# A change to a kernel

A Trainium2 kernel in raw Bass for eight cores. Each change is traced through the code before it is run; then its result is given, and at the end why.

## The inputs

The reference program's inputs, by name, type and shape, before any split over the cores:

~~~text
L0_attn_x: float32 [4, 4096, 1024]
L0_attn_qW: float32 [4, 256, 256]
L0_attn_qb: float32 [4, 256]
L0_attn_kW: float32 [4, 256, 256]
L0_attn_kb: float32 [4, 256]
L0_attn_vW: float32 [4, 256, 256]
L0_attn_vb: float32 [4, 256]
L0_attn_oW: float32 [4, 256, 256]
L0_attn_ob: float32 [4, 256]
L0_attn_J: float32 [1024]
L0_ffn_weight: float32 [1024, 1024]
L0_ffn_bias: float32 [1024]
L1_attn_Wq: float32 [1024, 1024]
L1_attn_bq: float32 [1024]
L1_attn_Wk: float32 [1024, 128]
L1_attn_bk: float32 [128]
L1_attn_Wv: float32 [1024, 128]
L1_attn_bv: float32 [128]
L1_attn_Wo: float32 [1024, 1024]
L1_attn_bo: float32 [1024]
L1_ffn_W_r: float32 [1024, 1024]
L1_ffn_W_k: float32 [1024, 1024]
L1_ffn_W_v: float32 [1024, 1024]
L1_ffn_mu_r: float32 [1024]
L1_ffn_mu_k: float32 [1024]
~~~

## The kernel

This version passes the check below. Parts that the changes do not touch are left out, as marked.

~~~python
import numpy as np
import ml_dtypes
import contextlib
import concourse.bass as bass
import concourse.mybir as mybir
from concourse.bass_utils import run_bass_kernel_spmd
F32 = mybir.dt.float32
BF16 = mybir.dt.bfloat16
F32R = mybir.dt.float32r
I32 = mybir.dt.int32
AF = mybir.ActivationFunctionType
ALU = mybir.AluOpType
AX = mybir.AxisListType
MAGIC = float(np.float32(1.5 * 2 ** 23))
D = 1024
SEQ = 4096
SPAN = 2176
NSL = SPAN // 128
QUAT_TAB = {
    (0, 0): (0, 1), (0, 1): (1, -1), (0, 2): (2, -1), (0, 3): (3, -1),
    (1, 0): (1, 1), (1, 1): (0, 1), (1, 2): (3, -1), (1, 3): (2, 1),
    (2, 0): (2, 1), (2, 1): (3, 1), (2, 2): (0, 1), (2, 3): (1, -1),
    (3, 0): (3, 1), (3, 1): (2, -1), (3, 2): (1, 1), (3, 3): (0, 1),
}
BIAS_SGN = np.array([[1, -1, -1, -1], [1, 1, 1, -1], [1, -1, 1, 1], [1, 1, -1, 1]],
                    np.float32)
TILES = [(2048, 128), (0, 512), (512, 512), (1024, 512), (1536, 512)]
NT = len(TILES)
STEPS = [(T, c, hh, s) for T, (a, w) in enumerate(TILES) for c in range(8) for hh in (0, 1)
         for s in range(16 * w // 512)]
NST = len(STEPS)
SPP = [32 * w // 512 for a, w in TILES]
BASE = [sum(8 * SPP[t] for t in range(T)) for T in range(NT + 1)]
HSP = [16 * w // 512 for a, w in TILES]
HEADS = [(T, c, hh) for T in range(NT) for c in range(8) for hh in (0, 1)]
HBASE = [BASE[T] + (2 * c + hh) * HSP[T] for T, c, hh in HEADS]
RING = 6
VS = 66 * 16
def q_tile(i):
    return (i + 1) % NT
def a_units():
    out = []
    for i in range(8):
        out += [("k", i, 0), ("k", i, 1), ("v", i, 0), ("v", i, 1)]
        if i < NT:
            out += [("q", i, 0), ("q", i, 1)]
    return out
def b_plan():
    plan = {e: {} for e in ("pe", "dve", "act", "pool", "sp")}
    def put(e, it, *what):
        plan[e].setdefault(it, []).append(what)
    def phase(T, p):
        return BASE[T] + 16 * p
    def half(at, name, T, j, nh):
        ic = 0
        for p, n in ((1, 1), (2, 1), (3, 1), (4, 1), (5, 2), (6, 2)):
            put("pe", at + 5 + 2 * p, name, T, j, nh, ic, ic + n)
            ic += n
        put("dve", at + 18, "z1" if name == "o" else "z2", T, j, nh)
    def first(T, R, j, p):
        put("pool", phase(R, p) + 1, "xb", T, j)
        for nh in range(2):
            half(phase(R, p + nh), "o", T, j, nh)
        put("dve", phase(R, p + 1) + 18.5, "st1", T, j)
        put("act", phase(R, p + 2) + 6, "r1", T, j)
        put("dve", phase(R, p + 2) + 9, "n1", T, j)
    def quantised(T, j, a, b):
        put("dve", a, "qa", T, j)
        put("dve", b, "qb", T, j)
        put("sp", b + 4, "t", T, j)
        if T != "w":
            put("pool", b + 6, "xf", T, j)
    def second(T, R, j, p, st, r, n, y):
        for nh in range(2):
            half(phase(R, p + nh), "f", T, j, nh)
        put("dve", st, "st2", T, j)
        put("act", r, "r2", T, j)
        put("dve", n, "n2", T, j)
        put("sp", y, "y2", T, j)
    for k in range(8):
        a = (20, 44)[k] if k < 2 else phase(1, k - 2) + 5
        quantised("w", k, a, a + 0.5)
        put("sp", a - 60 if k > 3 else 0, "fw", k)
    put("sp", phase(1, 6), "fwst")
    for nh in range(2):
        put("sp", phase(1, 6) + 1 + nh, "wld", 0, "o", nh)
        put("sp", phase(1, 8 + nh) + 19, "wld", 0, "f", nh)
        put("sp", phase(1, 12 + nh) + 19, "wld", 1, "o", nh)
    put("sp", phase(1, 3), "xld", 0, 0)
    first(0, 1, 0, 8)
    quantised(0, 0, phase(1, 10) + 10, phase(1, 11) + 6)
    second(0, 1, 0, 12, phase(1, 13) + 18.5, phase(1, 14) + 6, phase(1, 14) + 9, phase(1, 14) + 12)
    for j in range(4):
        put("sp", phase(1, 14) + 13 if j == 0 else phase(1, 8) + j, "xld", 1, j)
    for R in range(2, NT):
        T = R - 1
        for j in range(4):
            first(T, R, j, 2 * j)
            quantised(T, j, phase(R, 2 * j + 5) + 6, phase(R, 2 * j + 6) + 6)
            at = phase(R, 10 + 2 * j)
            end = R == NT - 1 and j == 3
            second(T, R, j, 8 + 2 * j, phase(R, 9 + 2 * j) + 18.5, *((at + 3, at + 5, at + 6) if end else
                                                                      (at + 6, at + 9, at + 12)))
            put("sp", at + (7 if end else 16), "xld", R, j)
        for nh in range(2):
            put("sp", phase(R, 6 + nh) + 19, "wld", T, "f", nh)
            put("sp", phase(R, 14 + nh) + 19, "wld", R, "o", nh)
    L = NT - 1
    B = BASE[L]
    put("pool", B + 100, "w1qkv")
    put("sp", B + 220, "x2", 4)
    for i in range(2):
        put("sp", B + 230, "x2", i)
    E = NST + 8
    put("sp", E, "wld", L, "f")
    put("sp", E + 1, "x2", 2)
    put("pool", E + 1, "wk")
    put("pool", E + 24, "w1o")
    put("pool", E + 75, "wr")
    def prep(i, at):
        for n, e in enumerate(at):
            put("pe", e, "pre", *i, n)
            put("dve" if n == 1 else "act", e + 0.5, "prev", *i, n)
    def last(j, o, z1, n1, q, z2, n2):
        put("pool", NST - 8 + 2 * j, "xb", L, j)
        for i in range(8):
            put("pe", o + 0.1 * i, "o", L, j, i // 4, 2 * (i % 4), 2 * (i % 4) + 2)
        for nh in range(2):
            put("dve", z1 + 0.1 * nh, "z1", L, j, nh)
        put("dve", z1 + 0.2, "st1", L, j)
        put("act", z1 + 2.6, "r1", L, j)
        put("dve", n1, "n1", L, j)
        put("dve", q, "qa", L, j)
        put("dve", q + 0.1, "qb", L, j)
        put("pool", q + 8, "xf", L, j)
        put("pe", q + 8.6, "t", L, j)
        put("act", q + 9.2, "tev", L, j)
        for i in range(8):
            put("pe", q + 10.4 + 0.1 * i, "f", L, j, i // 4, 2 * (i % 4), 2 * (i % 4) + 2)
        for nh in range(2):
            put("dve", z2 + 0.1 * nh, "z2", L, j, nh)
        put("dve", z2 + 0.2, "st2", L, j)
        put("act", z2 + 3, "r2", L, j)
        put("dve", n2, "n2", L, j)
        put("sp", n2, "y2", L, j)
    last(0, E + 5, E + 8.6, E + 15.2, E + 24.2, E + 42.4, E + 54)
    last(1, E + 9, E + 12.2, E + 19.2, E + 33.8, E + 55, E + 66.6)
    last(2, E + 14, E + 16.2, E + 23.2, E + 45.4, E + 67.6, E + 70.6)
    last(3, E + 18, E + 20.2, E + 32.8, E + 58, E + 71.6, E + 76)
    prep((4, -1), [E + 0.5 * n for n in range(10)])
    prep((0, -1), [E + e for e in (13.5, 17.5, 21.7, 23.5, 25.3, 27, 28.8, 30.6, 32.4, 38)])
    prep((1, -1), [E + 40 + 2.1 * n for n in range(10)])
    prep((2, -1), [E + 62.1 + 1.8 * n for n in range(10)])
    for j in range(4):
        e = E + 80 + 5 * j
        put("pe", e, "yt", L, j)
        put("act", e + 0.4, "yte", L, j)
        prep((3, j), [e + 0.5 + 0.45 * n for n in range(10)])
    whole = {"pe": NST + 8, "dve": NST + 13, "act": NST, "pool": 0, "sp": NST + 8}
    for e in plan:
        seq = {}
# ... lines 162 to 165 left out
PAIR_AT = {"s": 0.0, "mx": 0.4, "ex": 1.38, "tp": 2.22, "pt": 2.93}
HALF_AT = {"pv": (10.29, 10.12), "na": (11.35, 10.59), "o": (13.86, 14.07), "z3": (14.17, 14.65),
           "r": (20.53, 19.33), "sga": (20.92, 21.67), "k": (22.42, 22.64), "relu": (23.77, 23.78),
           "sq": (24.72, 26.66), "v": (25.96, 24.89), "u": (25.64, 24.58)}
CHUNK_AT = {"resl": 4.9, "res": 6.08, "at": 11.44, "ate": 12.72, "st3": 14.91, "r3": 15.7, "n3": 15.16,
            "xt": 15.24, "xte": 16.27, "mix": 21.45, "sg1": 22.91, "sg2": 25.29, "z4": 29.48, "st4": 32.47,
            "r4": 34.6, "n4": 38.02, "st": 33.83}
ENGINE = {"pe": ("s", "tp", "pv", "at", "o", "xt", "r", "k", "v"),
          "dve": ("mx", "na", "z3", "st3", "n3", "u", "st4", "n4"),
          "act": ("ex", "ate", "r3", "xte", "sga", "sg1", "sg2", "relu", "r4"),
          "pool": ("resl", "res", "mix", "sq", "z4"), "sp": ("st",)}
def c_plan():
    plan = {}
    for e, names in ENGINE.items():
        seq = []
        for t in range(NSL):
            for name in names:
# ... lines 183 to 186 left out
                else:
                    seq.append((8 * t + CHUNK_AT[name], name, t))
            seq += [(8 * t + p + PAIR_AT["pt"], "pt", t, p) for p in range(8) if e == ("act" if p % 2 else "dve")]
        plan[e] = [w[1:] for w in sorted(seq)]
    return plan
class Counts:
    def __init__(self, nc, stack, known):
        self.nc, self.stack, self.known = nc, stack, known
        self.handles, self.n, self.value = {}, {}, {}
    def handle(self, sem):
        if sem not in self.handles:
            self.handles[sem] = self.stack.enter_context(self.nc.semaphore("S_" + sem))
            self.n[sem] = 0
        return self.handles[sem]
    def up(self, sem, *key, by=1):
        h = self.handle(sem)
        self.n[sem] += by
        self.value[(sem,) + key] = self.n[sem]
        return h, by
    def at(self, sem, *key):
        if self.known and (sem,) + key not in self.known:
            raise KeyError((sem,) + key)
        return self.handle(sem), self.known.get((sem,) + key, 1)
def build_program(known):
    nc = bass.Bass("TRN2", target_bir_lowering=False, dynamic_dma_scratch_size=8192)
    def din(name, shape, dt=F32):
        return nc.dram_tensor(name, shape, dt, kind="ExternalInput").ap()
    XF = din("XF", [D, SEQ])
    XST = din("XST", [SPAN, D])
    QW = din("QW", [4, 256, 256]); QB4 = din("QB4", [128, 8])
    KW = din("KW", [4, 256, 256]); KB4 = din("KB4", [128, 8])
    KWS = din("KWS", [4, 256, 256]); KB4S = din("KB4S", [128, 8])
    VW = din("VW", [4, 256, 256]); VBI = din("VBI", [1, D])
    OW = din("OW", [4, 256, 256]); OBI = din("OBI", [1, D])
    JV = din("JV", [128, 8])
    FW = din("FW", [D, D]); FB = din("FB", [1, D])
# ... lines 223 to 226 left out
    WRT = din("WRT", [D, D]); WKT = din("WKT", [D, D]); WVT = din("WVT", [D, D])
    MUR = din("MUR", [128, 8]); MUK = din("MUK", [128, 8])
    BANDM = din("BANDM", [128, 384], BF16)
    IDENT = din("IDENT", [128, 128])
    QD = nc.dram_tensor("QD", [8, 128, SPAN], BF16, kind="Internal").ap()
    WOD = nc.dram_tensor("WOD", [128, 8 * D], BF16, kind="Internal").ap()
    FWD = nc.dram_tensor("FWD", [128, 8 * D], BF16, kind="Internal").ap()
    OBD = nc.dram_tensor("OBD", [1, D], F32, kind="Internal").ap()
    SUMD = nc.dram_tensor("SUMD", [16 * NT, 512], F32, kind="Internal").ap()
    Y2SP = nc.dram_tensor("Y2SP", [SPAN, D], BF16, kind="Internal").ap()
    YOUT = nc.dram_tensor("YOUT", [SPAN, D], F32, kind="ExternalOutput").ap()
    stack = contextlib.ExitStack()
    with (
        nc.sbuf_tensor("TY2", [128, 20000], F32) as TY2t,
        nc.sbuf_tensor("TY3", [128, 19456], F32) as TY3t,
        nc.sbuf_tensor("TE", [128, 20480], BF16) as TEt,
        nc.sbuf_tensor("TX", [128, 5120], F32) as TXt,
        nc.sbuf_tensor("BIASB", [128, 64], F32) as BIASB_t,
        nc.sbuf_tensor("SMALL", [128, 192], F32) as SMALL_t,
        nc.sbuf_tensor("IDB", [128, 128], BF16) as IDB_t,
        nc.psum_tensor("PALL", [128, 4096], F32) as PALL_t,
        stack,
        nc.Block() as block,
    ):
        C = Counts(nc, stack, known)
        up, at = C.up, C.at
        TY2 = TY2t.ap(); TY3 = TY3t.ap(); TE = TEt.ap(); TX = TXt.ap()
        BIASB = BIASB_t.ap(); SMALL = SMALL_t.ap(); PALL = PALL_t.ap(); IDB = IDB_t.ap()
        def bview(t, byte_off, cols):
            return t.bitcast(BF16)[:, byte_off // 2:byte_off // 2 + cols]
        def fview(t, byte_off, cols):
            return t.bitcast(F32)[:, byte_off // 4:byte_off // 4 + cols]
        def PB(b, a, n, dt=None):
            if dt is not None:
                return PALL.bitcast(dt)[:, 1024 * b + a: 1024 * b + a + n]
            return PALL[:, 512 * b + a: 512 * b + a + n]
        def KB(c, a, n, p0=0, np_=128):
            return TY3.bitcast(BF16)[p0:p0 + np_, c * SEQ + a:c * SEQ + a + n]
        VALL = bview(TY2, 0, 32 * VS + 64)
        def VB(sub, a):
            return VALL[:, sub * VS:sub * VS + VS].rearrange("p (h d) -> p h d", d=66)[:, a // 64:a // 64 + 8, 0:64]
        def ONES(sub):
            return VALL[:, sub * VS:sub * VS + VS].rearrange("p (h d) -> p h d", d=66)[:, :, 64:66]
        def VONE(sub, h):
            return VALL[:, sub * VS + 66 * h:sub * VS + 66 * h + 128]
        def KTB(sgn, w, ih, half):
            a = (0 if sgn > 0 else 2048) + (w * 2 + ih) * 256 + half * 128
            return bview(TE, 24576, 4096)[:, a:a + 128]
        def QTB(sgn, w, ih, half):
            a = (0 if sgn > 0 else 2048) + (w * 2 + ih) * 256 + half * 128
            return bview(TE, 32768, 4096)[:, a:a + 128]
        VWB = bview(TE, 0, 8 * D)
        VPOS = bview(TY2, 61440, 2048)
        OPOS = bview(TY2, 57344, 2048)
        def OSTG(comp):
            return bview(TY2, 40960 + comp * 4096, 2048)
        VBST = fview(TY2, 36864, 1024)
        OBST = fview(TY2, 32768, 1024)
        OBROW = fview(TY2, 28672, 1024)
        def XA(p, c, a, n):
            if p == 0:
                return bview(TE, 16384, 4096)[:, c * 512 + a:c * 512 + a + n]
            return bview(TY3, 65536, 4096)[:, c * 512 + a:c * 512 + a + n]
        def SQ(h, j, n):
            return TX[:, h * 2048 + j * 512:h * 2048 + j * 512 + n]
        VBB = TX[:, 4096:5120]
        ONEF = TX[:, 0:128]
        def QS(h, j, n):
            return bview(TY2, 67712 + h * 4096, 2048)[:, j * 512:j * 512 + n]
        WB = bview(TE, 0, 8 * D)
        def EXPS(m):
            return bview(TE, 16384, RING * 1024)[:, (m % RING) * 1024:(m % RING + 1) * 1024]
        OBB = fview(TE, 28672, 1024)
        def QB(g, w, p0=0, np_=128):
            return TE[p0:p0 + np_, 16384 + g % 4 * 512:16384 + g % 4 * 512 + w]
        def Z(j):
            return TX[:, (j % 4) * 1024:(j % 4 + 1) * 1024]
        FBB = TX[:, 4096:5120]
        def ATT(T, c):
            k = (8 * T + c - 8) % 12 * 512 if T else 4096 + 128 * c
            return bview(TY3, 65536, 6144)[:, k:k + TILES[T][1]]
        SHIFT = BIASB[:, 59:60]
        TQ = fview(TY2, 67712, 512)
        MQ = fview(TY2, 69760, 512)
        XD = bview(TY2, 71808, 1024)
        def NUM1(T, c):
            return fview(TY2, 75904 + (0 if T else c % 4 * 512), TILES[T][1])
        def DEN1(T, c):
            return fview(TY2, 77952 + (0 if T else c % 4 * 512), TILES[T][1])
        def XDT(T, j):
            return bview(TE, 38912, 1024) if T < NT - 1 and j % 2 else bview(TY2, 73856, 1024)
        def Y2O(T, j):
            return bview(TE, 36864, 1024) if T < NT - 1 else bview(TY2, 51200 + 2048 * j, 1024)
        def TEV(T):
            return "teva" if T == NT - 1 else "tdm"
        def read(T):
            return "tmm" if T == NT - 1 else "tdm"
        def PBANK(T, nh):
            return 4 + nh if T == NT - 1 else 7 - nh
        def HEND(T, c, hh):
            return BASE[T] + (2 * c + hh + 1) * HSP[T] - 1
        FWB = bview(TY2, 34816, 8 * D)
        def WFF(T):
            return WB if T < NT - 1 else FWB
# ... lines 331 to 333 left out
        XLAST = bview(TY3, 20480, D)
        B1VB = fview(TY3, 22528, 128)
        def X2(i, ic, a, n):
            t = bview(TY3, 24576 + 8192 * i, 4096) if i < 4 else XLAST
            w = 512 if i < 4 else 128
            return t[:, ic * w + a:ic * w + a + n]
        def K1(a, n, p0=0, np_=128):
            return TY3.bitcast(BF16)[p0:p0 + np_, 28672 + a:28672 + a + n]
        def V1(kc, n=1):
            return bview(TE, 32768 + kc * 256, n * 128)
        def Q1(c, a, n, p0=0, np_=128):
            return TY2.bitcast(BF16)[p0:p0 + np_, c * SPAN + a:c * SPAN + a + n]
        W1OB = bview(TE, 0, 8 * D)
        WRB = bview(TY2, 34816, 8 * D)
        WKB = bview(TE, 16384, 8 * D)
        WVB = bview(TY3, 0, 8 * D)
        def PT(t, p):
            return bview(TY2, 51200 + ((8 * t + p) % 9) * 1536, 768)
        def PX(t, p):
            return bview(TY3, 24576 + (p % 4) * 1536, 768)
        def Z3(t):
            return fview(TY3, 30720 + (t % 2) * 4096, D)
        def X3(t):
            return bview(TY3, 38912 + (t % 4) * 2048, D)
        def Z4(t):
            return fview(TY3, 47104 + (t % 2) * 4096, D)
# ... lines 360 to 362 left out
        def X3T(t):
            return bview(TY3, 65536 + (t % 2) * 2064, 1032).rearrange("p (c x) -> p c x", x=129)
        XR = bview(TY3, 69664, D)
        BAND = bview(TY3, 71712, 384)
        def EDGES(hh):
            return bview(TY3, 71712 + 128 * hh, 512).rearrange("p (x c) -> p x c", c=256)[64 * hh:64 * hh + 64, :, 0:64]
        MU = fview(TY3, 72480, 16)
        def DEN(t, a, n):
            return SMALL[:, (t % 2) * 16 + a:(t % 2) * 16 + a + n]
        def NEGM(t, a, n):
            return SMALL[:, 32 + (t % 2) * 16 + a:32 + (t % 2) * 16 + a + n]
        UNITS = a_units()
        NU = len(UNITS)
        UIDX = {u: i for i, u in enumerate(UNITS)}
        BP = b_plan()
        PREP = [(i, -1, oc) for i in (4, 0, 1, 2) for oc in range(10)]
# ... lines 379 to 381 left out
        def part_of(i, j):
            return (0, TILES[q_tile(i)][1]) if j < 0 else (128 * j, 128)
        def readout(w):
            return ("yte",) + w[:2] if w[2] == "yt" else ("prevv" if w[2] == 1 else "prev",) + w
        CP = c_plan()
        tbank = {w: n % 2 for n, w in enumerate(w for w in CP["pe"] if w[0] in ("tp", "at", "xt"))}
        LASTB = (NT - 1, TILES[-1][1] // 128 - 1)
        def prev_chunk(T, j):
            if T == "w":
                return ("w", j - 1) if j else None
            if j:
                return (T, j - 1)
            return (T - 1, TILES[T - 1][1] // 128 - 1) if T else ("w", 7)
        @block.sync
        def _(y):
            y.dma_start(out=SMALL[:, 0:8], in_=JV).then_inc(*up("jload", by=16))
            y.dma_start(out=SMALL[:, 8:16], in_=KB4).then_inc(*up("kb4", by=16))
            y.dma_start(out=SMALL[:, 48:56], in_=KB4S).then_inc(*up("kb4s", by=16))
            y.dma_start(out=VBST, in_=VBI.broadcast_to([128, D])).then_inc(*up("vbst", by=16))
            y.dma_start(out=SMALL[:, 16:24], in_=QB4).then_inc(*up("qb4", by=16))
            y.dma_start(out=OBST, in_=OBI.broadcast_to([128, D])).then_inc(*up("obst", by=16))
            for comp in range(4):
# ... lines 404 to 414 left out
            def q_load(g):
                T, c, hh = HEADS[g]
                a, w = TILES[T]
                for p in (0, 64):
                    y.dma_start(out=QB(g, w, p, 64), in_=QD[c, 64 * hh:64 * hh + 64, a:a + w]
                                ).then_inc(*up("ql%d" % (g % 4), g, by=16))
# ... lines 421 to 431 left out
            def beside(it):
                for name, *k in BP["sp"].get(it, ()):
                    if name == "fw":
                        if k[0] >= 4:
                            y.wait_ge(*at("quant", "w", k[0] - 4))
                        y.dma_start(out=Z(k[0]), in_=FW[128 * k[0]:128 * k[0] + 128, :]
                                    ).then_inc(*up("zl%d" % (k[0] % 4), "w", k[0], by=16))
                    elif name == "t":
                        T, j = k
                        y.wait_ge(*at("quant", T, j))
                        if T == "w":
                            dst = WB.rearrange("p (c o) -> p c o", o=D)[:, :, 128 * j:128 * j + 128]
                        else:
                            dst = XDT(T, j).rearrange("p (c o) -> p c o", o=128)
                            if j >= 2 or T >= 2:
                                y.wait_ge(*at("fmm", *((T, j - 2) if j >= 2 else (T - 1, j + 2)), 1))
                            elif T == 1 and j == 0:
                                y.wait_ge(*at("fmm", 0, 0, 1))
                        y.dma_start_transpose(dst, XD).then_inc(*up("tdm", T, j, by=16))
                    elif name == "fwst":
                        y.wait_ge(*at("tdm", "w", 7))
                        y.dma_start(out=FWD, in_=WB).then_inc(*up("fwst", by=16))
                    elif name == "wld":
                        T, which, *nh = k
                        y.wait_ge(*at("fwst"))
                        wide = [f.rearrange("p (c n) -> p c n", n=D) for f in (WFF(T), WOD, FWD)]
                        if which == "o":
                            cols = slice(512 * nh[0], 512 * nh[0] + 512)
                            y.wait_ge(*at("wost"))
                            if T:
                                y.wait_ge(*at("fmm", T - 1, TILES[T - 1][1] // 128 - 1, nh[0]))
                            y.dma_start(out=WB.rearrange("p (c n) -> p c n", n=D)[:, :, cols], in_=wide[1][:, :, cols]
                                        ).then_inc(*up("wld%d" % nh[0], T, which, by=16))
                        else:
                            y.wait_ge(*(at("omm", T, TILES[T][1] // 128 - 1, nh[0]) if T < NT - 1 else at("pv", NST - 1)))
                            for n in nh or (0, 1):
                                cols = slice(512 * n, 512 * n + 512)
                                y.dma_start(out=wide[0][:, :, cols], in_=wide[2][:, :, cols]
                                            ).then_inc(*up("wld%d" % n, T, which, by=16))
                    elif name == "xld":
                        T, j = k
                        if T > 1 or T == 1 and j == 0:
                            y.wait_ge(*at("y2sp", T - 1, j))
                        else:
                            y.wait_ge(*at("quant", "w", 4 + j))
                        r0 = TILES[T][0] + 128 * j
                        y.dma_start(out=Z(j), in_=XST[r0:r0 + 128, :]).then_inc(*up("zl%d" % j, T, j, by=16))
                    elif name == "y2":
                        T, j = k
                        r0 = TILES[T][0] + 128 * j
                        y.wait_ge(*at("n2", T, j))
                        y.dma_start(out=Y2SP[r0:r0 + 128, :], in_=Y2O(T, j)).then_inc(*up("y2sp", T, j, by=16))
                    elif name == "x2":
                        i, = k
                        a, w = TILES[q_tile(i)]
                        y.wait_ge(*at("y2sp", q_tile(i), w // 128 - 1))
                        y.wait_ge(*at("sc", BASE[4] + (4 + i if i < 4 else 3) * SPP[4] - 1))
                        y.dma_start_transpose((bview(TY3, 24576 + 8192 * i, 4096) if i < 4 else XLAST
                                               ).rearrange("p (c n) -> p c n", n=w), Y2SP[a:a + w, :]
                                              ).then_inc(*up("x2_%d" % i, by=16))
# ... lines 492 to 527 left out
        def _(g):
            def table(dst, W_ap, sem):
                g.dma_start(out=dst.rearrange("p (w h c) -> p w h c", h=2, c=256),
                            in_=W_ap.rearrange("w (h p) c -> p w h c", p=128)).then_inc(*up(sem, by=16))
            def x_load(i):
                src = XF[:, 512 * i:512 * i + 512].rearrange("(c p) n -> p c n", p=128)
                dst = (bview(TE, 16384, 4096) if i % 2 == 0 else bview(TY3, 65536, 4096)
                       ).rearrange("p (c n) -> p c n", n=512)
                if i >= 2:
                    kind = ("q" if i - 2 < NT else "v", i - 2, 1)
                    g.wait_ge(*at("amm", UIDX[kind], 3))
                for c in range(0, 8, 4):
                    g.dma_start(out=dst[:, c:c + 4, :], in_=src[:, c:c + 4, :]).then_inc(*up("x%d" % (i % 2), i, by=16))
# ... lines 541 to 548 left out
            for w in range(4):
                for ob in range(4):
                    d_, s_ = OBROW[0:1, ob * 256:(ob + 1) * 256], OBST[0:1, w * 256:(w + 1) * 256]
                    sgn = float(BIAS_SGN[ob, w])
                    if w == 0:
                        op = g.tensor_scalar(d_, s_, sgn, None, ALU.mult)
                    else:
                        if ob == 0:
                            g.wait_ge(*at("obw", w - 1))
                        op = g.tensor_tensor(d_, d_, s_, ALU.add if sgn > 0 else ALU.subtract)
                op.then_inc(*(up("obw", w) if w < 3 else up("obrow")))
            for i in range(2, 8):
                if i == 5:
                    g.wait_ge(*at("amm", UIDX[("k", 3, 1)], 3))
                    table(bview(TE, 24576, 2048), KWS, "kpos2")
                x_load(i)
            def weight(dst, W_ap, sem):
                g.dma_start(out=dst.rearrange("p (c n) -> p c n", c=8), in_=W_ap.rearrange("(c p) n -> p c n", p=128)
                            ).then_inc(*up(sem, by=16))
            def beside(it):
                for name, *k in BP["pool"].get(it, ()):
                    if name == "xb":
                        T, j = k
                        g.wait_ge(*at("obb"))
                        g.wait_ge(*at("zl%d" % j, T, j))
                        g.tensor_tensor(Z(j), Z(j), OBB, ALU.add).then_inc(*up("xb", T, j))
                    elif name == "xf":
                        T, j = k
                        g.wait_ge(*at("fbb"))
                        g.wait_ge(*at("quant", T, j))
                        g.tensor_tensor(Z(j), Z(j), FBB, ALU.add).then_inc(*up("xf", T, j))
                    elif name == "w1qkv":
                        g.wait_ge(*at("sc", BASE[4] + 2 * SPP[4] - 1))
                        weight(W1QB, W1Q, "w1q")
                        g.wait_ge(*at("sc", BASE[4] + 3 * SPP[4] - 1))
                        weight(W1KB, W1K, "w1k")
                        weight(W1VB, W1V, "w1v")
                        g.dma_start(out=B1VB, in_=B1V.broadcast_to([128, 128])).then_inc(*up("b1v", by=16))
                    elif name == "w1o":
                        g.wait_ge(*at("omm", NT - 1, 3, 1))
                        weight(W1OB, W1O, "w1o")
                    elif name == "wk":
                        g.wait_ge(*at("pv", NST - 1))
                        g.wait_ge(*at("xb", NT - 1, 3))
                        weight(WKB, WKT, "wk")
                    else:
                        g.wait_ge(*at("fmm", NT - 1, 3, 1))
                        weight(WRB, WRT, "wr")
            for it in BP["pool"]:
                beside(it)
            g.wait_ge(*at("y2sp", *LASTB))
            g.wait_ge(*at("pre", *PREP[-1]))
            weight(WVB, WVT, "wv")
            g.memset(X3T(1)[:, :, 128:129], 0.0).then_inc(*up("x3zero"))
            for name, t, *k in CP["pool"]:
                if name == "resl":
                    if t >= 2:
# ... lines 606 to 609 left out
                elif name == "res":
                    g.wait_ge(*at("b1o"))
                    g.wait_ge(*at("resl%d" % (t % 2), t))
                    g.tensor_tensor(Z3(t), Z3(t), B1BB, ALU.add).then_inc(*up("res", t))
                elif name == "mix":
                    new, old = X3T(t)[:, :, 1:129], X3T(t)[:, :, 0:128]
# ... lines 616 to 625 left out
                    for i, (dst, name_) in enumerate(((XR, "rmm"), (XK, "kmm"))):
# ... lines 627 to 633 left out
                        g.wait_ge(*at("mixm", t, i))
                        g.tensor_tensor(dst.rearrange("p (c x) -> p c x", x=128), m3, old, ALU.add
                                        ).then_inc(*up("mix", t, i))
                elif name == "sq":
# ... lines 638 to 644 left out
                else:
                    g.wait_ge(*at("u", t, 0))
                    g.wait_ge(*at("u", t, 1))
                    g.tensor_tensor(Z4(t), Z4(t), X3(t), ALU.add).then_inc(*up("z4", t))
        @block.scalar
        def _(s):
            s.wait_ge(*at("jred"))
            s.activation(SMALL[:, 32:40], SMALL[:, 24:32], AF.Sin, accum_out=SMALL[:, 40:41]).then_inc(*up("sin"))
            for u, (kind, i, h) in enumerate(UNITS):
                if kind == "v":
                    continue
                n = 512 if kind == "k" else TILES[q_tile(i)][1]
                col = 0 if kind == "q" else 8 if i < 4 else 42
                for j in range(4):
                    oc = h + 2 * j
                    s.wait_ge(*at("amm", u, j))
                    if j == 0:
                        s.wait_ge(*at("bias"))
                        if u >= 2:
                            before = [w for w in range(u) if UNITS[w][0] != "v" and UNITS[w][2] == h][-1]
                            s.wait_ge(*at("aev", before, 3))
                    s.activation(SQ(h, j, n), PB(4 * (u % 2) + j, 0, n), AF.Square,
                                 bias=BIASB[:, col + oc:col + oc + 1]).then_inc(*up("sq", u, j))
                s.wait_ge(*at("ssum", u))
                s.activation(SQ(h, 0, n), SQ(h, 0, n), AF.Ln, bias=BIASB[:, 62:63]).then_inc(*up("sqln", u))
                s.wait_ge(*at("sqln", u))
                s.activation(SQ(h, 0, n), SQ(h, 0, n), AF.Exp, scale=-0.5).then_inc(*up("rn", u))
            def rstd_b(name, T, j):
                base = 96 + 16 * j if name == "r1" else 160
                var = SMALL[:, base + 13:base + 14]
                s.wait_ge(*at(name + "v", T, j))
                s.activation(var, var, AF.Ln, bias=BIASB[:, 61:62]).then_inc(*up(name + "ln", T, j))
                s.wait_ge(*at(name + "ln", T, j))
                s.activation(var, var, AF.Exp, scale=-0.5).then_inc(*up(name, T, j))
            def beside(it):
                for name, T, j, *k in BP["act"].get(it, ()):
                    if name in ("r1", "r2"):
                        rstd_b(name, T, j)
                        continue
                    if name == "tev":
                        s.wait_ge(*at("tmm", T, j))
                        s.wait_ge(*at("fmm", *prev_chunk(T, j), 1))
                        s.activation(XDT(T, j), PB(4, 0, 1024, BF16), AF.Copy).then_inc(*up("teva", T, j))
                        continue
                    if name == "yte":
                        s.wait_ge(*at("yt", T, j))
                        s.activation(bview(TY3, 24576 + 8192 * 3, 4096).rearrange("p (c n) -> p c n", n=512)
                                     [:, :, 128 * j:128 * j + 128],
                                     PB(pbank[(T, j, "yt")], 0, 1024, BF16).rearrange("p (c n) -> p c n", n=128),
                                     AF.Copy).then_inc(*up("yte", T, j))
                        continue
                    oc, = k
                    x, w = part_of(T, j)
                    a = TILES[q_tile(T)][0] + x
                    s.wait_ge(*at("pre", T, j, oc))
                    s.wait_ge(*at("b1"))
                    if oc == 0:
                        dst, col = K1(128 + a, w), 40
                    else:
                        dst, col = Q1(oc - 2, a, w), 30 + oc
                        if (T, j, oc) == PREP[2]:
                            s.wait_ge(*at("hd", NT - 1, 7, 1))
                    s.activation(dst, PB(pbank[(T, j, oc)], 0, w), AF.Identity, bias=BIASB[:, col:col + 1]
                                 ).then_inc(*up("prev", T, j, oc))
            s.wait_ge(*at("cv"))
            s.activation(BIASB[:, 59:60], BIASB[:, 63:64], AF.Exp).then_inc(*up("shift"))
            for m in range(NST):
                beside(m)
                s.wait_ge(*at("sc", m))
                if m >= RING:
                    s.wait_ge(*at("pv", (m - RING) | 1))
                s.activation(EXPS(m), PB(2 * (m % 3), 0, 1024), AF.Exp, scale=0.125).then_inc(*up("exp", m))
            for it in BP["act"]:
                if it >= NST:
                    beside(it)
            s.wait_ge(*at("y2sp", *LASTB))
            for name, t, *k in CP["act"]:
                if name == "ex":
                    p, = k
                    s.wait_ge(*at("mx", t, p))
                    for hh in (0, 1):
                        c = 2 * p + hh
                        if hh == 0 and 8 * t + p >= 4:
                            s.wait_ge(*at("tp", t if p > 3 else t - 1, (p - 4) % 8))
                        op = s.activation(PX(t, p)[:, hh * 384:hh * 384 + 384], PB(2 * (p % 2) + hh, 0, 384), AF.Exp,
                                          bias=NEGM(t, c, 1), scale=1.0, accum_out=DEN(t, 8 * hh + p, 1))
                    op.then_inc(*up("ex", t, p))
# ... lines 732 to 751 left out
                elif name == "sga":
                    nh, = k
                    s.wait_ge(*at("rmm", t, nh))
                    if t:
                        s.wait_ge(*at("sg2", t - 1))
                    s.activation(EX[:, 512 * nh:512 * nh + 512], PB(6 + nh, 0, 512), AF.Exp, scale=-1.0
                                 ).then_inc(*up("sga", t, nh))
                elif name == "sg1":
                    s.wait_ge(*at("sga", t, 0))
                    s.wait_ge(*at("sga", t, 1))
                    s.activation(EX, EX, AF.Ln, bias=BIASB[:, 60:61]).then_inc(*up("sg1", t))
                elif name == "sg2":
                    s.wait_ge(*at("sg1", t))
                    if t:
                        s.wait_ge(*at("u", t - 1, 0))
                        s.wait_ge(*at("u", t - 1, 1))
                    s.activation(SG, EX, AF.Exp, scale=-1.0).then_inc(*up("sg2", t))
                elif name == "relu":
                    nh, = k
# ... lines 771 to 774 left out
                else:
                    col = 141 if name == "r3" else 157
                    var = SMALL[:, col:col + 1]
                    s.wait_ge(*at(name + "v", t))
                    s.activation(var, var, AF.Ln, bias=BIASB[:, 61:62]).then_inc(*up(name + "ln", t))
                    s.wait_ge(*at(name + "ln", t))
                    s.activation(var, var, AF.Exp, scale=-0.5).then_inc(*up(name, t))
        @block.vector
        def _(v):
            def chain(op):
                op.then_inc(*up("dv", C.n.get("dv", 0)))
                v.wait_ge(C.handle("dv"), C.n["dv"])
            v.memset(BIASB[:, 62:63], 1e-6)
            v.memset(BIASB[:, 61:62], 1e-5)
            v.memset(BIASB[:, 60:61], 1.0)
            v.memset(ONEF, 1.0).then_inc(*up("vset"))
            v.wait_ge(*at("jload"))
            chain(v.tensor_scalar(SMALL[:, 24:32], SMALL[:, 0:8], float(1 / (2 * np.pi)), MAGIC, ALU.mult, ALU.add))
            chain(v.tensor_scalar(SMALL[:, 24:32], SMALL[:, 24:32], MAGIC, None, ALU.subtract))
            v.scalar_tensor_tensor(SMALL[:, 24:32], SMALL[:, 24:32], float(-2 * np.pi), SMALL[:, 0:8], ALU.mult, ALU.add
                                   ).then_inc(*up("jred"))
            v.wait_ge(*at("kpos"))
            v.tensor_scalar(bview(TE, 28672, 2048), bview(TE, 24576, 2048), -1.0, None, ALU.mult).then_inc(*up("kneg", 0))
            def bias_cols(col, src):
                for w in range(4):
                    for ob in range(4):
                        d_ = BIASB[:, col + 2 * ob:col + 2 * ob + 2]
                        s_ = SMALL[:, src + 2 * w:src + 2 * w + 2]
                        sgn = float(BIAS_SGN[ob, w])
                        if w == 0:
                            op = v.tensor_scalar(d_, s_, sgn, None, ALU.mult)
                        else:
                            op = v.tensor_tensor(d_, d_, s_, ALU.add if sgn > 0 else ALU.subtract)
                    if w < 3:
                        chain(op)
# ... lines 810 to 814 left out
            v.wait_ge(*at("qb4"))
            bias_cols(0, 16).then_inc(*up("bias"))
            v.wait_ge(*at("vbst"))
            for w in range(4):
                for ob in range(4):
                    d_, s_ = VBB[:, ob * 256:(ob + 1) * 256], VBST[:, w * 256:(w + 1) * 256]
                    sgn = float(BIAS_SGN[ob, w])
                    if w == 0:
                        op = v.tensor_scalar(d_, s_, sgn, None, ALU.mult)
                    else:
                        op = v.tensor_tensor(d_, d_, s_, ALU.add if sgn > 0 else ALU.subtract)
                chain(op)
            v.wait_ge(*at("csum"))
            v.tensor_scalar(BIASB[:, 63:64], PB(4, 0, 1), 0.1 / 1024.0, None, ALU.mult).then_inc(*up("cv"))
            def big_weight(dst, pos, comp):
                for ob in range(4):
                    w_idx, sgn = QUAT_TAB[(ob, comp)]
                    op = v.tensor_scalar(dst.rearrange("p (h c) -> p h c", c=D)[:, :, ob * 256:(ob + 1) * 256],
                                         pos[:, w_idx * 512:(w_idx + 1) * 512].rearrange("p (h c) -> p h c", c=256),
                                         float(sgn), None, ALU.mult)
                return op
            v.wait_ge(*at("vpos"))
            for comp in range(4):
                big_weight(VWB[:, comp * 2048:(comp + 1) * 2048], VPOS, comp).then_inc(*up("vwb", comp))
            v.wait_ge(*at("qpos"))
            v.tensor_scalar(bview(TE, 36864, 2048), bview(TE, 32768, 2048), -1.0, None, ALU.mult).then_inc(*up("qneg"))
            for u, (kind, i, h) in enumerate(UNITS):
                if kind == "v":
# ... lines 843 to 870 left out
                v.wait_ge(*at("sq", u, 1))
                v.tensor_tensor(SQ(h, 0, n), SQ(h, 0, n), SQ(h, 1, n), ALU.add).then_inc(*up("s01", u))
                v.wait_ge(*at("sq", u, 3))
                v.tensor_tensor(SQ(h, 2, n), SQ(h, 2, n), SQ(h, 3, n), ALU.add).then_inc(*up("s23", u))
                v.wait_ge(*at("s01", u))
                v.wait_ge(*at("s23", u))
                v.tensor_tensor(SQ(h, 0, n), SQ(h, 0, n), SQ(h, 2, n), ALU.add).then_inc(*up("ssum", u))
                v.wait_ge(*at("rn", u))
                if kind == "q" and i:
                    v.wait_ge(*at("qst%d" % h, i - 1))
                for j in range(4):
                    oc = h + 2 * j
                    dst = KB(oc, 512 * i, n) if kind == "k" else QS(h, j, n)
                    v.scalar_tensor_tensor(dst, PB(4 * (u % 2) + j, 0, n), BIASB[:, col + oc:col + oc + 1], SQ(h, 0, n),
                                           ALU.add, ALU.mult).then_inc(*up("aev", u, j))
            def quant(T, j, nh):
                z = Z(j)
# ... lines 888 to 915 left out
            def add_half(name, T, j, nh, mm, base_ready):
                zh = Z(j)[:, nh * 512:nh * 512 + 512]
                v.wait_ge(*at(*base_ready))
                v.wait_ge(*at(mm, T, j, nh))
                v.tensor_tensor(zh, PB(PBANK(T, nh), 0, 512), zh, ALU.add).then_inc(*up(name, T, j, nh))
            def stats(name, T, j, base, done):
                for nh in range(2):
                    v.wait_ge(*at(name, T, j, nh))
                    op = v.bn_stats(SMALL[:, base + 6 * nh:base + 6 * nh + 6], Z(j)[:, nh * 512:nh * 512 + 512])
                chain(op)
                v.bn_aggr(SMALL[:, base + 12:base + 14], SMALL[:, base:base + 12]).then_inc(*up(done, T, j))
            def beside(it):
                for name, T, j, *k in BP["dve"].get(it, ()):
                    if name in ("qa", "qb"):
                        quant(T, j, 0 if name == "qa" else 1)
                    elif name == "z1":
                        add_half("z1", T, j, k[0], "omm", ("xb", T, j))
                    elif name == "st1":
                        stats("z1", T, j, 96 + 16 * j, "r1v")
                    elif name == "n1":
                        v.wait_ge(*at("r1", T, j))
                        v.tensor_scalar(Z(j), Z(j), SMALL[:, 108 + 16 * j:109 + 16 * j],
                                        SMALL[:, 109 + 16 * j:110 + 16 * j], ALU.subtract, ALU.mult
                                        ).then_inc(*up("n1", T, j))
                    elif name == "z2":
                        add_half("z2", T, j, k[0], "fmm", ("xf", T, j))
                    elif name == "st2":
                        stats("z2", T, j, 160, "r2v")
                    elif name == "prev":
                        x, w = part_of(T, j)
                        if (T, j, 1) == PREP[1]:
                            v.wait_ge(*at("sc", NST - 1))
                            v.wait_ge(*at("y2sp", NT - 2, 3))
                            v.memset(K1(0, 128), 0.0)
                            v.memset(K1(128 + SPAN, 128), 0.0)
                            v.memset(V1(0), 0.0)
                            v.memset(V1(1 + NSL), 0.0).then_inc(*up("pads"))
                            v.wait_ge(*at("b1v"))
                        v.wait_ge(*at("pre", T, j, 1))
                        v.tensor_tensor(V1(1 + 4 * T + x // 128, w // 128).rearrange("p (c d) -> p c d", d=128),
                                        PB(pbank[(T, j, 1)], 0, w).rearrange("p (c d) -> p c d", d=128),
                                        B1VB.unsqueeze(1).broadcast_to([128, w // 128, 128]), ALU.add
                                        ).then_inc(*up("prevv", T, j, 1))
                    elif name == "n2":
                        v.wait_ge(*at("r2", T, j))
                        if T < NT - 1 and prev_chunk(T, j)[0] != "w":
                            v.wait_ge(*at("y2sp", *prev_chunk(T, j)))
                        v.tensor_scalar(Y2O(T, j), Z(j), SMALL[:, 172:173], SMALL[:, 173:174], ALU.subtract, ALU.mult
                                        ).then_inc(*up("n2", T, j))
            def head_out(T, c, hh):
                w = TILES[T][1]
                lo = 64 * hh
                v.wait_ge(*at("shift"))
                v.wait_ge(*at("pv", HEND(T, c, hh)))
                v.tensor_scalar(DEN1(T, c)[lo:lo + 1, :], PB(6 + hh, 0, w)[64:65, :], SHIFT[64:65, :], None, ALU.mult
                                ).then_inc(*up("den", T, c, hh))
                v.tensor_scalar(NUM1(T, c)[lo:lo + 64, :], PB(6 + hh, 0, w)[0:64, :], SHIFT[0:64, :], None, ALU.mult
                                ).then_inc(*up("hd", T, c, hh))
            def pair_out(T, c):
# ... lines 975 to 978 left out
                DN = DEN1(T, c)
# ... lines 980 to 999 left out
            NA_FIRST = 0 if HALF_AT["na"][0] < HALF_AT["na"][1] else 1
            for name, t, *k in CP["dve"]:
# ... lines 1002 to 1028 left out
                elif name == "z3":
# ... lines 1030 to 1032 left out
                    v.wait_ge(*at("omm1", t, nh))
                    v.tensor_tensor(zh, PB(6 + nh, 0, 512), zh, ALU.add).then_inc(*up("z3", t, nh))
                elif name in ("st3", "st4"):
                    z, base = (Z3(t), 128) if name == "st3" else (Z4(t), 144)
# ... lines 1037 to 1069 left out
        def _(t):
            t.wait_ge(*at("sin"))
            t.wait_ge(*at("vset"))
            t.matmul(PB(4, 0, 1), ONEF, SMALL[:, 40:41], start=True, stop=True).then_inc(*up("csum"))
            for u, (kind, i, h) in enumerate(UNITS):
                n = TILES[q_tile(i)][1] if kind == "q" else 512
# ... lines 1076 to 1102 left out
            def free(b):
                if bank[b]:
                    t.wait_ge(*at(*bank[b]))
# ... lines 1106 to 1138 left out
            def product(name, T, j, nh, ics, lhs, weight, done):
                b = PBANK(T, nh)
                if ics[0] == 0:
                    free(b)
                for ic in range(*ics):
                    op = t.matmul(PB(b, 0, 512), lhs(ic), weight[:, ic * D + nh * 512:ic * D + nh * 512 + 512],
                                  start=(ic == 0), stop=(ic == 7))
                if ics[1] == 8:
                    op.then_inc(*up(name, T, j, nh))
                    bank[b] = (done, T, j, nh)
            def beside(it):
                for name, T, j, *part in BP["pe"].get(it, ()):
                    if name == "o":
                        nh, *ics = part
                        if ics[0] == 0:
                            t.wait_ge(*at("wld%d" % nh, T, "o"))
                            t.wait_ge(*at("att", T, 7))
                        product("omm", T, j, nh, ics, lambda ic: ATT(T, ic)[:, 128 * j:128 * j + 128], WB, "z1")
                    elif name == "t":
                        t.wait_ge(*at("quant", T, j))
                        t.wait_ge(*at("idb"))
                        free(4)
                        for c in range(8):
                            op = t.transpose(PB(4, c * 128, 128, BF16), XD[:, c * 128:c * 128 + 128], IDB)
                        op.then_inc(*up("tmm", T, j))
                        bank[4] = (TEV(T), T, j)
                    elif name == "yt":
                        n = PREP.index((T, j, "yt"))
                        t.wait_ge(*at("n2", T, j))
                        t.wait_ge(*at(*readout(PREP[n - 4])))
                        for c in range(8):
                            op = t.transpose(PB(pbank[PREP[n]], c * 128, 128, BF16), Y2O(T, j)[:, c * 128:c * 128 + 128],
                                             IDB)
                        op.then_inc(*up("yt", T, j))
                    elif name == "pre":
                        oc, = part
                        n = PREP.index((T, j, oc))
                        if oc == 0:
                            t.wait_ge(*(at("x2_%d" % T) if j < 0 else at("yte", NT - 1, j)))
                        if n < 3:
                            t.wait_ge(*at(("w1k", "w1v", "w1q")[oc]))
                        if n >= 4:
                            t.wait_ge(*at(*readout(PREP[n - 4])))
                        elif n == 0:
                            t.wait_ge(*at("exp", NST - 1))
                        a, w = part_of(T, j)
                        dst = PB(pbank[PREP[n]], 0, w)
                        for x in range(0, w, 128 if oc == 1 else w):
                            for ic in range(8):
                                if oc == 1:
                                    op = t.matmul(dst[:, x:x + 128], X2(T, ic, a + x, 128),
                                                  W1VB[:, 128 * ic:128 * ic + 128], start=(ic == 0), stop=(ic == 7))
                                else:
                                    lhsT = (W1KB[:, 128 * ic:128 * ic + 128] if oc == 0 else
                                            W1QB[:, D * ic + 128 * (oc - 2):D * ic + 128 * (oc - 1)])
                                    op = t.matmul(dst, lhsT, X2(T, ic, a, w), start=(ic == 0), stop=(ic == 7))
                        op.then_inc(*up("pre", T, j, oc))
                    else:
                        nh, *ics = part
                        if ics[0] == 0:
                            t.wait_ge(*at("wld%d" % nh, T, "f"))
                            t.wait_ge(*at(TEV(T), T, j))
                        product("fmm", T, j, nh, ics, lambda ic: XDT(T, j)[:, 128 * ic:128 * ic + 128], WFF(T), "z2")
# ... lines 1202 to 1220 left out
            def square(name, t_, nh, lhs, weight, done):
                free(6 + nh)
                for ic in range(8):
                    op = t.matmul(PB(6 + nh, 0, 512), lhs[:, 128 * ic:128 * ic + 128],
                                  weight[:, ic * D + nh * 512:ic * D + nh * 512 + 512], start=(ic == 0), stop=(ic == 7))
                op.then_inc(*up(name, t_, nh))
                bank[6 + nh] = done
# ... lines 1228 to 1314 left out
def build():
    return build_program(build_program({})[1])[0]
# ... lines 1317 to 1364 left out
def out_slice(core):
    return (0, 0, SEQ - SPAN + 129) if core % 2 == 0 else (129, SEQ - SPAN + 129, SPAN - 129)
def kernel(**inputs):
    nc = build()
    in_maps = [make_inputs(c, inputs) for c in range(8)]
    res = run_bass_kernel_spmd(nc, in_maps, core_ids=list(range(8)))
    out = np.empty((4, SEQ, D), np.float32)
    for c in range(8):
        l0, g0, n = out_slice(c)
        out[c // 2, g0:g0 + n] = res.results[c]["YOUT"][l0:l0 + n]
    return out
~~~

## The check

Each version is built for the chip and then run in the instruction-level simulator with its race detector on. The run must end, and the outputs must be finite and agree with the reference within bounds. A version can fail by a data race, a semaphore race, a deadlock, NaN or inf, wrong values, a read of memory that it has not written, or a refusal by the build. The simulator fills memory that was never written with NaN and refuses most reads of bytes that still belong to an earlier tile.

## Change 1, to the kernel above

~~~diff
--- before.py
+++ after.py
@@ -62,7 +62,7 @@
         for nh in range(2):
             half(phase(R, p + nh), "o", T, j, nh)
         put("dve", phase(R, p + 1) + 18.5, "st1", T, j)
-        put("act", phase(R, p + 2) + 6, "r1", T, j)
+        put("pool", phase(R, p + 2) + 6, "r1", T, j)
         put("dve", phase(R, p + 2) + 9, "n1", T, j)
     def quantised(T, j, a, b):
         put("dve", a, "qa", T, j)
@@ -74,7 +74,7 @@
         for nh in range(2):
             half(phase(R, p + nh), "f", T, j, nh)
         put("dve", st, "st2", T, j)
-        put("act", r, "r2", T, j)
+        put("pool", r, "r2", T, j)
         put("dve", n, "n2", T, j)
         put("sp", y, "y2", T, j)
     for k in range(8):
@@ -122,13 +122,13 @@
             put("pe", e, "pre", *i, n)
             put("dve" if n == 1 else "act", e + 0.5, "prev", *i, n)
     def last(j, o, z1, n1, q, z2, n2):
-        put("pool", NST - 8 + 2 * j, "xb", L, j)
+        put("pool", NST + 7.5 if j == 3 else NST - 8 + 2 * j, "xb", L, j)
         for i in range(8):
             put("pe", o + 0.1 * i, "o", L, j, i // 4, 2 * (i % 4), 2 * (i % 4) + 2)
         for nh in range(2):
             put("dve", z1 + 0.1 * nh, "z1", L, j, nh)
         put("dve", z1 + 0.2, "st1", L, j)
-        put("act", z1 + 2.6, "r1", L, j)
+        put("pool", z1 + 2.6, "r1", L, j)
         put("dve", n1, "n1", L, j)
         put("dve", q, "qa", L, j)
         put("dve", q + 0.1, "qb", L, j)
@@ -140,7 +140,7 @@
         for nh in range(2):
             put("dve", z2 + 0.1 * nh, "z2", L, j, nh)
         put("dve", z2 + 0.2, "st2", L, j)
-        put("act", z2 + 3, "r2", L, j)
+        put("pool", z2 + 3, "r2", L, j)
         put("dve", n2, "n2", L, j)
         put("sp", n2, "y2", L, j)
     last(0, E + 5, E + 8.6, E + 15.2, E + 24.2, E + 42.4, E + 54)
@@ -567,7 +567,15 @@
                             ).then_inc(*up(sem, by=16))
             def beside(it):
                 for name, *k in BP["pool"].get(it, ()):
-                    if name == "xb":
+                    if name in ("r1", "r2"):
+                        T, j = k
+                        base = 96 + 16 * j if name == "r1" else 160
+                        var = SMALL[:, base + 13:base + 14]
+                        g.wait_ge(*at(name + "v", T, j))
+                        g.tensor_scalar(var, var, 1e-5, None, ALU.add).then_inc(*up(name + "e", T, j))
+                        g.wait_ge(*at(name + "e", T, j))
+                        g.tensor_tensor(var, var, BIASB[:, 58:59], ALU.pow).then_inc(*up(name, T, j))
+                    elif name == "xb":
                         T, j = k
                         g.wait_ge(*at("obb"))
                         g.wait_ge(*at("zl%d" % j, T, j))
@@ -669,18 +677,8 @@
                 s.activation(SQ(h, 0, n), SQ(h, 0, n), AF.Ln, bias=BIASB[:, 62:63]).then_inc(*up("sqln", u))
                 s.wait_ge(*at("sqln", u))
                 s.activation(SQ(h, 0, n), SQ(h, 0, n), AF.Exp, scale=-0.5).then_inc(*up("rn", u))
-            def rstd_b(name, T, j):
-                base = 96 + 16 * j if name == "r1" else 160
-                var = SMALL[:, base + 13:base + 14]
-                s.wait_ge(*at(name + "v", T, j))
-                s.activation(var, var, AF.Ln, bias=BIASB[:, 61:62]).then_inc(*up(name + "ln", T, j))
-                s.wait_ge(*at(name + "ln", T, j))
-                s.activation(var, var, AF.Exp, scale=-0.5).then_inc(*up(name, T, j))
             def beside(it):
                 for name, T, j, *k in BP["act"].get(it, ()):
-                    if name in ("r1", "r2"):
-                        rstd_b(name, T, j)
-                        continue
                     if name == "tev":
                         s.wait_ge(*at("tmm", T, j))
                         s.wait_ge(*at("fmm", *prev_chunk(T, j), 1))
@@ -787,6 +785,7 @@
             v.memset(BIASB[:, 62:63], 1e-6)
             v.memset(BIASB[:, 61:62], 1e-5)
             v.memset(BIASB[:, 60:61], 1.0)
+            v.memset(BIASB[:, 58:59], -0.5)
             v.memset(ONEF, 1.0).then_inc(*up("vset"))
             v.wait_ge(*at("jload"))
             chain(v.tensor_scalar(SMALL[:, 24:32], SMALL[:, 0:8], float(1 / (2 * np.pi)), MAGIC, ALU.mult, ALU.add))
~~~

### Trace

1. Hunks in order.
- `first`: `r1` moves from the act plan to the pool plan, same position.
- `second`: `r2` likewise.
- `last`: `xb(L,3)` moves from NST-2 to NST+7.5; the others keep NST-8+2j. `r1` and `r2` move to the pool plan.
- Pool `beside`: new branch with `tensor_scalar` add 1e-5 and `tensor_tensor` `ALU.pow` with `BIASB[:, 58:59]`, on SMALL columns base+13; semaphores `r1e`, `r2e`, `r1`, `r2`.
- Scalar: `rstd_b` and its dispatch go, with `r1ln` and `r2ln`.
- Vector: memset of `BIASB[:, 58:59]` to -0.5 before `vset`.

2. Operand legality. `g.tensor_scalar(var, var, 1e-5, None, ALU.add)` and `g.tensor_tensor(var, var, BIASB[:, 58:59], ALU.pow)` use fp32 [128,1] views of SBUF. The Trainium skill bars GpSimd from PSUM only, and neither SMALL nor BIASB is in PSUM. It does not say whether `pow` is offered on GpSimd, so a small refusal risk stays. Nothing printed forbids it. The function is (var+1e-5)^-0.5, equal to the old exp(-0.5·ln(var+1e-5)), where column 61 was the 1e-5 bias. The base is a variance plus a positive number, so no NaN arises. Values agree.

3. Is column 58 written before it is read, and by nothing else? Printed columns of BIASB: 0..7 (q), 8..15 and 42..49 (k), 32..39 and 40 (prev), 59 (shift), 60 to 63. The allocation is 64 columns. Column 58 is inside it and has no other printed writer; some loads into BIASB are left out. The memset stands in front of the `vset` memset on DVE. The Pool read comes after `g.wait_ge(*at("r1v", T, j))`, whose increment is on a `bn_aggr` far later on DVE, with many DVE waits between (`chain` first). The skill gives ScalarE and VectorE queues as strict FIFO, and that increment fires on completion of an instruction issued long after the memset. Closed.

4. Pool read after write on var. The skill warns that consecutive Pool instructions are no barrier between cores. Here `g.wait_ge(*at(name + "e", T, j))` sits between the add and the pow, and each core works on its own partitions besides. DVE's `n1` and `n2` wait on `r1` and `r2`, incremented by the pow. The writer before is `bn_aggr`, awaited through `r1v`/`r2v`. Closed.

5. Reuse of base 160 by `r2`. Columns 160..173 are shared by every chunk. In `last`, DVE order is n2(0) E+54, st2(1) E+55.2, n2(1) E+66.6, st2(2) E+67.8, n2(2) E+70.6, st2(3) E+71.8. Each st2 follows the n2 that waited on the Pool's pow, so Pool's write is over before `bn_aggr` rewrites 172..173. For `r1` the bases are 96, 112, 128, 144, per j, and n1(j) precedes the next st1 of that j on DVE. Later, phase C's bases 128 and 144 are written by DVE after those n1. Closed.

6. Semaphore counts. `r1`, `r2`, `r1e`, `r2e` each have one incrementing engine, Pool, and values are recorded in Pool program order by `up`. Two names go and two come, so the number of semaphores does not grow. The increments are awaited in the same engine's order for the e-names. Closed.

7. Deadlock in the regular rounds. The merging lines of `b_plan` are partly left out; positions are taken as sorted. For R=2, T=1: xb(j) at phase 2j +1, r1(j) at phase 2j+2 +6, xf(j) at phase 2j+6 +12, r2(j) at phase 10+2j +6. DVE: st1(j) at phase 2j+1 +18.5 (= phase 2j+2 +2.5), then Pool r1 at +6, n1 at +9. z2 second half and st2(0) at phase 9 +18 and +18.5, Pool r2(0) phase 10 +6, n2 +9, y2 +12, xld +16. Each of these waits goes from a lower position to a higher one. r2(1,3) falls at phase(2,16)+6, which is phase(3,0)+6, after xb(2,0) at phase(3,0)+1; that xb needs xld(2,0) at phase(2,10)+16 only. xb(2,3) at phase(3,6)+1 needs y2sp(1,3), from r2(1,3) far earlier. Round R=1 has xb at phase 8, r1 phase 10+6, xf phase 11+12, r2 phase 14+6: same direction.

8. Can `w1qkv`, which blocks Pool at B+100, hold up an r1? It waits for `sc` BASE[4]+2·32-1 and then BASE[4]+95. r1(3,2) lies at B+102 behind it and n1(3,2) on DVE at B+105. Score step 95 needs only work planned at or before that position, and r1(3,1) at B+70 is ahead on Pool. No cycle.

9. The end of round 4. BASE[4]+16·16 = NST, so for j=3 `at`=NST: r2(3,3) NST+3, n2 NST+5, y2 NST+6, xld(4,3) NST+7. With xb(L,3) left at NST-2, Pool would wait on zl3 which waits, through y2sp(3,3), on r2(3,3) behind it. Does the new place cure that? NST+7.5 is after NST+3 and after the xld; it is before `wk` at E+1 = NST+9, which waits for `at("xb", NT - 1, 3)`. xb(L,2) at NST-4 needs xld(4,2) at phase 14 +16 = NST-16, after r2(3,2) at phase 14 +6. Closed.

10. Pool in the tail. Order: wk E+1, r1(0) E+11.2, r1(1) 14.8, r1(2) 18.8, r1(3) 22.8, w1o 24, xf(0) 32.2, xf(1) 41.8, r2(0) 45.4, xf(2) 53.4, r2(1) 58, xf(3) 66, r2(2) 70.6, r2(3) 74.6, wr 75.
- wk waits for pv(NST-1); the steps up to that need no later Pool item.
- w1o waits for omm(4,3,1), PE at E+18.7. PE's bank wait there needs z1(2) at DVE E+16.2 and E+16.3, behind n1(0) E+15.2, which needs r1(0), ahead of w1o.
- n1(3) E+32.8 needs r1(3), ahead.
- xf(3) waits quant(3), DVE E+58.1; earlier DVE there is n2(0) E+54 (r2(0), ahead) and z2(1) E+55 (xf(1), ahead). n2(1) E+66.6 needs r2(1).
- r2(2) waits st2 at E+67.8, behind n2(1) whose r2(1) is ahead; n2(2) E+70.6 then follows.
- wr waits fmm(4,3,1), PE about E+69.1, needing teva(3) at E+67.2 and z2(2) for the bank; these need xf(2), ahead. No cycle.

11. Waits lost on ACT. `rstd_b` waited on DVE's `r1v`/`r2v`. Did a later ACT write lean on that? `teva` waits `tmm` and `fmm` of the previous chunk; `prev` waits `pre`, `b1` and, at PREP[2], `hd(NT-1,7,1)`; phase C starts after `y2sp` LASTB. EXPS waits `sc` and `pv`. Each names its own hazard. Column 61 is still read by phase C's r3 and r4. Closed.

12. Weighing. No fault is found. The riskiest new access is Pool's r2(3,3) against xb(L,3): it is closed by `put("pool", NST + 7.5 if j == 3 else ...)`. What remains is `pow` on GpSimd, column 58 in the lines left out, and the merge of the plan. The forecast is a pass.

Verdict before the run: it passes the check (chance of passing: 84 in 100).

### Result

The version passed the check. It also gave the right result on a Trainium2 chip.

## Why change 1 passed

A near version deadlocked:

~~~text
DeadlockException: Deadlock detected!
simulate(): machine quiescent with 5 timeline(s) still parked — deadlock:
  Core 0: PL waits for SP, SP waits for DVE, DVE waits for PL.
  Core 0: PL is stuck at I-1146 (EventSemaphore, just before kernel.py:582): S_zl3 (Sem123) is 80 and must be >= 96. SP I-844 (DMACopy, kernel.py:478) would add 16, but comes 5 instructions after I-839, where SP is stuck.
  Core 0: SP is stuck at I-839 (EventSemaphore, just before kernel.py:483): S_n2 (Sem143) is 12 and must be >= 13. DVE I-9365 (TensorScalarPtr, kernel.py:962) would add 1, but comes 2 instructions after I-9363, where DVE is stuck; 4 more instructions would add to it.
[cut]
~~~

From that version to this one:

~~~diff
--- before.py
+++ after.py
@@ -123,5 +123,5 @@
             put("dve" if n == 1 else "act", e + 0.5, "prev", *i, n)
     def last(j, o, z1, n1, q, z2, n2):
-        put("pool", NST - 8 + 2 * j, "xb", L, j)
+        put("pool", NST + 7.5 if j == 3 else NST - 8 + 2 * j, "xb", L, j)
         for i in range(8):
             put("pe", o + 0.1 * i, "o", L, j, i // 4, 2 * (i % 4), 2 * (i % 4) + 2)
~~~

The place most easily broken is the Pool order at the seam between tiles 3 and 4. In round 4, `at` for j=3 is `BASE[4]+256`, which is NST, so Pool's `r2(3,3)` is planned at NST+3, `n2` at NST+5, `y2` at NST+6 and `xld(4,3)` at NST+7. `put("pool", NST + 7.5 if j == 3 else ...)` puts `xb(4,3)` after all of them and before `wk` at NST+9, which waits for it.

The near version kept NST-2. Its message names the cycle. Pool is stuck on S_zl3 at 80, needing 96: loads w3, w7 and tiles 1 to 3 give 80, and `xld(4,3)` gives the sixth 16. SP is stuck on S_n2 at 12, needing 13, which is `n2(3,3)` (1+4+4+4). The message says that DVE waits for Pool; the code makes that wait `r2(3,3)`, behind `xb` on Pool.

The rule comes from the code and the message: a wait holds its whole queue, so whatever it transitively needs from that same queue must stand earlier on it. While `r2` was on ACT, `xb` at NST-2 could block Pool without blocking `r2`. `xb(4,2)` may stay at NST-4, because `r2(3,2)` is at NST-26 and `xld(4,2)` at NST-16.

The trace in hindsight. The forecast was right. Step 9 decided it: it placed `r2(3,3)` at NST+3 and named the cycle that `xb` at NST-2 would close, the one in the message. Steps 7 to 10 rest on the partly left-out end of `b_plan`, taken as sorting by position; step 3 rests on left-out lines for other users of column 58. The simulator run settles the build's acceptance of `ALU.pow` on Pool, the order and column 58 under the check. The chip's right result settles that Pool computes this `pow` well enough there.

To carry over. When work moves to another engine's in-order queue, check each wait already planned ahead of it there: if that wait needs, through other engines, the result of the moved work, it must be placed after it.
